# Thinning of cross-engine semaphore waits in the pair pipeline, and spreading of the group-norm statistics over four steps

A Trainium2 kernel in raw Bass, reviewed for correctness before it was run.

## The reference

~~~python
import numpy as np
import jax
import jax.numpy as jnp
def _softmax(x, axis=-1):
    return jax.nn.softmax(x, axis=axis)
def _gelu(x):
    return jax.nn.gelu(x, approximate=True)
def _silu(x):
    return jax.nn.silu(x)
def _sigmoid(x):
    return jax.nn.sigmoid(x)
def _layernorm(x, axis=-1, eps=1e-5):
    m = jnp.mean(x, axis=axis, keepdims=True)
    v = jnp.var(x, axis=axis, keepdims=True)
    return (x - m) / jnp.sqrt(v + eps)
def _scatter_add(tgt, idx, src, axis=0):
    return tgt.at[idx].add(src)
def _segment_sum(src, seg, n):
    return jax.ops.segment_sum(src, seg, n)
kernel_name = 'mk_conv_preact_d1_conv_nchw128_236278'
def setup_inputs(seed: int = 0):
    np.random.seed(seed)
    _w = jnp.asarray
    def _rec_inputs():
        import jax
        import jax.numpy as jnp
        _gk = jax.random.key(seed)
        x = -0.000125 + 0.9999 * jax.random.normal(jax.random.fold_in(_gk, 1), (16, 128, 256, 64), jnp.float32)
        return x
    x = _rec_inputs()
    def _L0_conv_setup():
        import jax, jax.numpy as jnp
        import numpy as np
        def _conv1x1_relu(x, w, b):
            y = jnp.einsum('oc,bchw->bohw', w, x) + b[None, :, None, None]
            return jax.nn.relu(y)
        key = jax.random.key(seed)
        ks = jax.random.split(key, 9)
        B, C, H, W = (16, 128, 256, 64)
        s = 1.0 / np.sqrt(C)
        return {'rep': jax.random.normal(ks[0], (B, C, H, W), jnp.float32), 'wq': jax.random.normal(ks[1], (C, C), jnp.float32) * s, 'bq': jax.random.normal(ks[2], (C,), jnp.float32) * 0.02, 'wk': jax.random.normal(ks[3], (C, C), jnp.float32) * s, 'bk': jax.random.normal(ks[4], (C,), jnp.float32) * 0.02, 'wv': jax.random.normal(ks[5], (C, C), jnp.float32) * s, 'bv': jax.random.normal(ks[6], (C,), jnp.float32) * 0.02, 'wfc': jax.random.normal(ks[7], (C, C), jnp.float32) * s, 'bfc': jax.random.normal(ks[8], (C,), jnp.float32) * 0.02}
    _L0_conv_all = _L0_conv_setup()
    _L0_conv_in = {k: v for k, v in _L0_conv_all.items() if k in ('wq', 'bq', 'wk', 'bk', 'wv', 'bv', 'wfc', 'bfc', )}
    del _L0_conv_all
    return {
        "x": x,
        "L0_conv_wq": _L0_conv_in["wq"],
        "L0_conv_bq": _L0_conv_in["bq"],
        "L0_conv_wk": _L0_conv_in["wk"],
        "L0_conv_bk": _L0_conv_in["bk"],
        "L0_conv_wv": _L0_conv_in["wv"],
        "L0_conv_bv": _L0_conv_in["bv"],
        "L0_conv_wfc": _L0_conv_in["wfc"],
        "L0_conv_bfc": _L0_conv_in["bfc"],
    }
def reference(x, L0_conv_wq, L0_conv_bq, L0_conv_wk, L0_conv_bk, L0_conv_wv, L0_conv_bv, L0_conv_wfc, L0_conv_bfc):
    import jax
    import jax.numpy as jnp
    def _L0_conv_ref(rep, wq, bq, wk, bk, wv, bv, wfc, bfc):
        import jax, jax.numpy as jnp
        import numpy as np
        def _conv1x1_relu(x, w, b):
            y = jnp.einsum('oc,bchw->bohw', w, x) + b[None, :, None, None]
            return jax.nn.relu(y)
        C = rep.shape[1]
        q = _conv1x1_relu(rep, wq, bq).transpose(0, 3, 2, 1)
        k = _conv1x1_relu(rep, wk, bk).transpose(0, 3, 2, 1)
        v = _conv1x1_relu(rep, wv, bv).transpose(0, 3, 2, 1)
        attn = jnp.einsum('bwhc,bwgc->bwhg', q, k) / jnp.sqrt(jnp.asarray(C, q.dtype))
        attn = jax.nn.softmax(attn, axis=-1)
        out = jnp.einsum('bwhg,bwgc->bwhc', attn, v)
        out = out.transpose(0, 3, 2, 1)
        return _conv1x1_relu(out, wfc, bfc)
    def _gn(v, G=32, eps=1e-5):
        B_, C_, H_, W_ = v.shape
        g = v.reshape(B_, G, C_ // G, H_, W_)
        m = jnp.mean(g, axis=(2, 3, 4), keepdims=True)
        s = jnp.var(g, axis=(2, 3, 4), keepdims=True)
        return ((g - m) / jnp.sqrt(s + eps)).reshape(v.shape)
    def _ln_c(v, eps=1e-6):
        m = jnp.mean(v, axis=1, keepdims=True)
        s = jnp.var(v, axis=1, keepdims=True)
        return (v - m) / jnp.sqrt(s + eps)
    def _ln_t(v, eps=1e-5):
        m = jnp.mean(v, axis=-1, keepdims=True)
        s = jnp.var(v, axis=-1, keepdims=True)
        return (v - m) / jnp.sqrt(s + eps)
    def _to_tokens(v):
        B_, C_, H_, W_ = v.shape
        return v.reshape(B_, C_, H_ * W_).transpose(0, 2, 1)
    def _from_tokens(t, like):
        B_, C_, H_, W_ = like.shape
        return t.transpose(0, 2, 1).reshape(B_, C_, H_, W_)
    x = x + _L0_conv_ref(_gn(x), L0_conv_wq, L0_conv_bq, L0_conv_wk, L0_conv_bk, L0_conv_wv, L0_conv_bv, L0_conv_wfc, L0_conv_bfc)
    return x
_drawn_inputs = setup_inputs
def setup_inputs(seed=0):
    import zlib
    import numpy as np
    out = dict(_drawn_inputs(seed))
    spreads = {}
    factors = {'L0_conv_wq': 3.861,
     'L0_conv_bq': 8.0,
     'L0_conv_wk': 3.132,
     'L0_conv_bk': 8.0,
     'L0_conv_bv': 7.481,
     'L0_conv_bfc': 3.952}
    for name, (base, spread) in spreads.items():
        noise = np.random.default_rng([zlib.crc32(name.encode()), seed]).standard_normal(out[name].shape)
        drawn = base * np.exp(spread * noise) if base else spread * noise
        out[name] = jnp.asarray(drawn.astype(out[name].dtype))
    for name, factor in factors.items():
        out[name] = (out[name] * factor).astype(out[name].dtype)
    return out
~~~

## The kernel before

This version passed the check below.

~~~python
from contextlib import ExitStack
import concourse.bass as bass
from concourse import mybir
F32 = mybir.dt.float32
F16 = mybir.dt.float16
ALU = mybir.AluOpType
ACT = mybir.ActivationFunctionType
AX = mybir.AxisListType
PAIR = 2
CHUNKS = 8
LEAD = 3
GROUPS = 32
EPS = 1e-5
def build(nc, x, wq, bq, wk, bk, wv, bv, wfc, bfc, out):
    B, C, H, W = x.shape
    PAIRS = W // PAIR
    N = B * PAIRS
    HW = H * W
    COLS = PAIR * H
    HALVES = H // 128
    GC = C // GROUPS
    CHUNK = HW // CHUNKS
    PIECE = 512
    PIECES = HW // PIECE
    PER_CHUNK = CHUNK // PIECE
    SCALE = float(C) ** -0.5
    assert C == 128 and H == 256 and COLS == 512 and B % 2 == 0 and PAIRS == 32
    x_dram = x.rearrange("b c h w -> b c (h w)")
    out_dram = out.rearrange("b c h w -> b c (h w)")
    with ExitStack() as ctx:
        def sb(name, shape, dt=F32):
            return ctx.enter_context(nc.sbuf_tensor(name, shape, dt))
        def bank(name):
            return ctx.enter_context(nc.psum_tensor(name, [128, 512], F32))
        def sem(name):
            return ctx.enter_context(nc.semaphore(name))
        X = [sb(f"x_sample{n}", [C, HW]) for n in range(2)]
        Xhw = [t[:, :].rearrange("c (h w) -> c h w", w=W) for t in X]
        xn = [sb(f"xn{n}", [C, COLS]) for n in range(2)]
        x_hi = [sb(f"x_hi{n}", [C, COLS], F16) for n in range(2)]
        x_lo = [sb(f"x_lo{n}", [C, COLS], F16) for n in range(2)]
        q32, k32 = sb("q32", [C, COLS]), sb("k32", [C, COLS])
        q_hi, q_lo = sb("q_hi", [C, COLS], F16), sb("q_lo", [C, COLS], F16)
        k_hi, k_lo = sb("k_hi", [C, COLS], F16), sb("k_lo", [C, COLS], F16)
        v_sb = [sb(f"v{n}", [128, PAIR, HALVES, C]) for n in range(2)]
        probs = [[sb(f"probs{n}_w{w}", [128, HALVES, H]) for w in range(PAIR)] for n in range(2)]
        probsT = [sb(f"probsT_w{w}", [128, HALVES, H]) for w in range(PAIR)]
        negmax = [sb(f"negmax_w{w}", [128, HALVES]) for w in range(PAIR)]
        sums = [sb(f"sums_w{w}", [128, HALVES]) for w in range(PAIR)]
        rsum = [sb(f"rsum_w{w}", [128, HALVES]) for w in range(PAIR)]
        o_hi, o_lo = sb("o_hi", [C, COLS], F16), sb("o_lo", [C, COLS], F16)
        y = sb("y", [C, COLS])
        ident = sb("ident", [128, 128])
        w_raw = sb("w_raw", [128, 4, C])
        wT_hi, wT_lo = sb("wT_hi", [C, 4, C], F16), sb("wT_lo", [C, 4, C], F16)
        b_raw = sb("b_raw", [C, 4])
        bq_scaled = sb("bq_scaled", [C, 1])
        bv_row = sb("bv_row", [1, C])
        minus_one = sb("minus_one", [1, 128])
        neg_bv = sb("neg_bv", [128, PAIR * HALVES, C])
        pieces = sb("pieces", [C, PIECES, 6])
        stat = sb("stat", [C, 32])
        statT, spreadT = sb("statT", [C, 32]), sb("spreadT", [C, 32])
        groupT = sb("groupT", [C, 32 // GC])
        group = sb("group", [C, 32])
        group_sq = sb("group_sq", [C, 32])
        var_eps = sb("var_eps", [C, 1])
        minus_half = sb("minus_half", [C, 1])
        mean_g = sb("mean_g", [C, 1])
        rstd_g = sb("rstd_g", [C, 1])
        q_ps, k_ps, vf_ps, o_ps = bank("q_ps"), bank("k_ps"), bank("vf_ps"), bank("o_ps")
        s_ps = [bank(f"s_ps{w}") for w in range(PAIR)]
        t_ps = [bank(f"t_ps{w}") for w in range(PAIR)]
        params_in = sem("params_in")
        loaded = [[sem(f"loaded{n}_{c}") for c in range(CHUNKS)] for n in range(2)]
        stored = [sem(f"stored{c}") for c in range(CHUNKS)]
        ident_done, wT_in_psum, wT_split, setup_vec = sem("ident_done"), sem("wT_in_psum"), sem("wT_split"), sem("setup_vec")
        xn_done, x_hi_done, x_lo_done = sem("xn_done"), sem("x_hi_done"), sem("x_lo_done")
        q_in_psum, k_in_psum, v_in_psum = sem("q_in_psum"), sem("k_in_psum"), sem("v_in_psum")
        q32_done, k32_done, v_done = sem("q32_done"), sem("k32_done"), sem("v_done")
        q_hi_done, q_lo_done, k_hi_done, k_lo_done = sem("q_hi_done"), sem("q_lo_done"), sem("k_hi_done"), sem("k_lo_done")
        s_in_psum = [sem(f"s_in_psum_w{w}") for w in range(PAIR)]
        max_done = [sem(f"max_done_w{w}") for w in range(PAIR)]
        exp_done = [sem(f"exp_done_w{w}") for w in range(PAIR)]
        rsum_done = [sem(f"rsum_done_w{w}") for w in range(PAIR)]
        probs_done = [sem(f"probs_done_w{w}") for w in range(PAIR)]
        t_in_psum = [sem(f"t_in_psum_w{w}") for w in range(PAIR)]
        probsT_done = [sem(f"probsT_done_w{w}") for w in range(PAIR)]
        o_in_psum, o_hi_done, o_lo_done = sem("o_in_psum"), sem("o_hi_done"), sem("o_lo_done")
        f_in_psum, y_done, res_done = sem("f_in_psum"), sem("y_done"), sem("res_done")
        pieces_done = sem("pieces_done")
        stat_chain, var_done, rstd_done = sem("stat_chain"), sem("var_done"), sem("rstd_done")
        def live(j):
            return not isinstance(j, int) or 0 <= j < N
        def wait(eng, semaphore, value):
            if not isinstance(value, int) or value > 0:
                eng.wait_ge(semaphore, value)
        def steps(eng, step, first, last):
            lo, hi = max(first, LEAD), min(last, N - LEAD - 1)
            hi -= (hi - lo + 1) % 2
            for i in range(first, lo):
                step(i, i % 2)
            with_loop = hi >= lo
            if with_loop:
                with eng.Fori(lo, hi, 2) as i:
                    step(i, lo % 2)
                    step(i + 1, (lo + 1) % 2)
            for i in range(hi + 1 if with_loop else lo, last + 1):
                step(i, i % 2)
        block = ctx.enter_context(nc.Block())
        @block.sync
        def _(sp):
            for c in range(CHUNKS):
                sp.dma_start(X[0][:, c * CHUNK:(c + 1) * CHUNK],
                             x_dram[0, :, c * CHUNK:(c + 1) * CHUNK]).then_inc(loaded[0][c], 16)
                if c == 0:
                    for n, w_dram in enumerate((wq, wk, wv, wfc)):
                        sp.dma_start(w_raw[:, n, :], w_dram).then_inc(params_in, 16)
                    for n, b_dram in enumerate((bq, bk, bv, bfc)):
                        sp.dma_start(b_raw[:, n:n + 1], b_dram.rearrange("(c a) -> c a", a=1)).then_inc(params_in, 16)
                    sp.dma_start(bv_row[:, :], bv.rearrange("(a c) -> a c", a=1)).then_inc(params_in, 16)
            for c in range(CHUNKS):
                sp.dma_start(X[1][:, c * CHUNK:(c + 1) * CHUNK],
                             x_dram[1, :, c * CHUNK:(c + 1) * CHUNK]).then_inc(loaded[1][c], 16)
            def store(s, buf, c):
                sp.dma_start(out_dram[s, :, c * CHUNK:(c + 1) * CHUNK],
                             X[buf][:, c * CHUNK:(c + 1) * CHUNK]).then_inc(stored[c], 16)
            def load(s, buf, c):
                sp.wait_ge(stored[c], (s - 1) * 16)
                sp.dma_start(X[buf][:, c * CHUNK:(c + 1) * CHUNK],
                             x_dram[s, :, c * CHUNK:(c + 1) * CHUNK]).then_inc(loaded[buf][c], 16)
            with sp.Fori(0, B - 3, 2) as s0:
                for buf in range(2):
                    s = s0 + buf
                    sp.wait_ge(res_done, (s + 1) * PAIRS)
                    for c in range(CHUNKS + 1):
                        if c < CHUNKS:
                            store(s, buf, c)
                        if c > 0:
                            load(s + 2, buf, c - 1)
            for s in (B - 2, B - 1):
                sp.wait_ge(res_done, (s + 1) * PAIRS)
                for c in range(CHUNKS):
                    store(s, s % 2, c)
            for c in range(CHUNKS):
                sp.wait_ge(stored[c], B * 16)
        @block.tensor
        def _(pe):
            def product(psum, pairs):
                for n, (stationary, moving) in enumerate(pairs):
                    last = nc.tensor.matmul(psum, stationary, moving, start=(n == 0), stop=(n == len(pairs) - 1))
                return last
            def step(i, par):
                nxt = 1 - par
                if live(i):
                    wait(pe, x_lo_done, i + 1)
                    wait(pe, x_hi_done, i + 1)
                    wait(pe, y_done, i - 2)
                    wait(pe, v_done, i)
                    for t in range(PAIR * HALVES):
                        tok = slice(t * 128, (t + 1) * 128)
                        last = product(vf_ps[:, t * C:(t + 1) * C],
                                       [(x_hi[par][:, tok], wT_hi[:, 2, :]), (x_hi[par][:, tok], wT_lo[:, 2, :]),
                                        (x_lo[par][:, tok], wT_hi[:, 2, :])])
                    last.then_inc(v_in_psum, 1)
                    wait(pe, q_hi_done, i + 1)
                    wait(pe, k_hi_done, i + 1)
                    wait(pe, q_lo_done, i + 1)
                    wait(pe, k_lo_done, i + 1)
                    for w in range(PAIR):
                        wait(pe, exp_done[w], i)
                        for a in range(HALVES):
                            rows = slice(w * H + a * 128, w * H + (a + 1) * 128)
                            keys = slice(w * H, (w + 1) * H)
                            last = product(s_ps[w][:, a * H:(a + 1) * H],
                                           [(q_hi[:, rows], k_hi[:, keys]), (q_hi[:, rows], k_lo[:, keys]),
                                            (q_lo[:, rows], k_hi[:, keys])])
                        last.then_inc(s_in_psum[w], 1)
                if live(i + 1):
                    wait(pe, x_hi_done, i + 2)
                    wait(pe, x_lo_done, i + 2)
                    for m, psum, read, ready in ((0, q_ps, q32_done, q_in_psum), (1, k_ps, k32_done, k_in_psum)):
                        wait(pe, read, i + 1)
                        product(psum[:, :], [(wT_hi[:, m, :], x_hi[nxt][:, :]), (wT_lo[:, m, :], x_hi[nxt][:, :]),
                                             (wT_hi[:, m, :], x_lo[nxt][:, :])]).then_inc(ready, 1)
                if live(i - 1):
                    for w in range(PAIR):
                        wait(pe, probs_done[w], i)
                        wait(pe, probsT_done[w], i - 1)
                        for a in range(HALVES):
                            for b in range(HALVES):
                                last = nc.tensor.transpose(t_ps[w][:, b * H + a * 128:b * H + (a + 1) * 128],
                                                           probs[nxt][w][:, a, b * 128:(b + 1) * 128], ident[:, :])
                        last.then_inc(t_in_psum[w], 1)
                if live(i - 2):
                    wait(pe, o_hi_done, i - 1)
                    wait(pe, o_lo_done, i - 1)
                    wait(pe, v_done, min(i + 1, N) if isinstance(i, int) else i + 1)
                    wait(pe, y_done, i - 2)
                    product(vf_ps[:, :], [(wT_hi[:, 3, :], o_hi[:, :]), (wT_lo[:, 3, :], o_hi[:, :]),
                                          (wT_hi[:, 3, :], o_lo[:, :])]).then_inc(f_in_psum, 1)
                if live(i - 1):
                    wait(pe, o_hi_done, i - 1)
                    wait(pe, o_lo_done, i - 1)
                    wait(pe, v_done, i)
                    for w in range(PAIR):
                        wait(pe, probsT_done[w], i)
                        last = product(o_ps[:, w * H:(w + 1) * H],
                                       [(v_sb[nxt][:, w, b, :], probsT[w][:, b, :]) for b in range(HALVES)])
                    last.then_inc(o_in_psum, 1)
            pe.wait_ge(ident_done, 2)
            pe.wait_ge(params_in, 9 * 16)
            for n in range(4):
                last = nc.tensor.transpose(q_ps[:, n * C:(n + 1) * C], w_raw[:, n, :], ident[:, :])
            last.then_inc(wT_in_psum, 1)
            pe.wait_ge(setup_vec, 1)
            nc.tensor.matmul(k_ps[:, 0:C], minus_one[:, :], bv_row[:, :], start=True, stop=True).then_inc(wT_in_psum, 1)
            pe.wait_ge(wT_split, 4)
            steps(pe, step, -1, N + 1)
        @block.scalar
        def _(act):
            def softmax_exp(j, par, w):
                wait(act, max_done[w], j + 1)
                wait(act, t_in_psum[w], j - 1)
                wait(act, probs_done[w], j)
                for a in range(HALVES):
                    last = nc.scalar.activation(probs[par][w][:, a, :], s_ps[w][:, a * H:(a + 1) * H], ACT.Exp,
                                                bias=negmax[w][:, a:a + 1], accum_out=sums[w][:, a:a + 1])
                last.then_inc(exp_done[w], 1)
            def step(i, par):
                nxt = 1 - par
                if live(i - 1):
                    softmax_exp(i - 1, nxt, 1)
                if live(i + 2):
                    wait(act, xn_done, i + 3)
                    wait(act, v_in_psum, i + 1)
                    nc.scalar.activation(x_hi[par][:, :], xn[par][:, :], ACT.Copy).then_inc(x_hi_done, 1)
                if live(i - 2):
                    wait(act, o_in_psum, i - 1)
                    wait(act, f_in_psum, i - 2)
                    wait(act, o_lo_done, i - 2)
                    nc.scalar.activation(o_hi[:, :], o_ps[:, :], ACT.Identity,
                                         bias=b_raw[:, 2:3]).then_inc(o_hi_done, 1)
                if live(i + 1):
                    wait(act, q_in_psum, i + 2)
                    wait(act, q_lo_done, i + 1)
                    nc.scalar.activation(q32[:, :], q_ps[:, :], ACT.Relu, bias=bq_scaled[:, :],
                                         scale=SCALE).then_inc(q32_done, 1)
                    wait(act, k_in_psum, i + 2)
                    wait(act, k_lo_done, i + 1)
                    nc.scalar.activation(k32[:, :], k_ps[:, :], ACT.Relu, bias=b_raw[:, 1:2]).then_inc(k32_done, 1)
                if live(i - 1):
                    wait(act, t_in_psum[0], i)
                    wait(act, o_in_psum, i - 1)
                    nc.scalar.activation(probsT[0][:, :, :], t_ps[0][:, :].rearrange("p (b h) -> p b h", h=H),
                                         ACT.Copy).then_inc(probsT_done[0], 1)
                if live(i + 1):
                    wait(act, q32_done, i + 2)
                    wait(act, s_in_psum[1], i + 1)
                    nc.scalar.activation(q_hi[:, :], q32[:, :], ACT.Copy).then_inc(q_hi_done, 1)
                if live(i):
                    softmax_exp(i, par, 0)
                if live(i - 2):
                    wait(act, f_in_psum, i - 1)
                    wait(act, res_done, i - 2)
                    nc.scalar.activation(y[:, :], vf_ps[:, :], ACT.Relu, bias=b_raw[:, 3:4]).then_inc(y_done, 1)
            act.wait_ge(params_in, 9 * 16)
            act.wait_ge(setup_vec, 2)
            steps(act, step, -2, N + 1)
        @block.gpsimd
        def _(pool):
            def rstd(s):
                pool.wait_ge(var_done, s + 1)
                nc.gpsimd.tensor_tensor(rstd_g[:, :], var_eps[:, :], minus_half[:, :], ALU.pow).then_inc(rstd_done, 1)
            def step(i, par):
                nxt = 1 - par
                if live(i - 1):
                    wait(pool, rsum_done[1], i)
                    nc.gpsimd.tensor_tensor(
                        probs[nxt][1][:, :, :], probs[nxt][1][:, :, :],
                        rsum[1][:, :].rearrange("p (a o) -> p a o", o=1).to_broadcast([128, HALVES, H]),
                        ALU.mult).then_inc(probs_done[1], 1)
                if live(i + 2):
                    wait(pool, x_hi_done, i + 3)
                    nc.gpsimd.tensor_tensor(x_lo[par][:, :], xn[par][:, :], x_hi[par][:, :],
                                            ALU.subtract).then_inc(x_lo_done, 1)
                if live(i + 1):
                    wait(pool, k_hi_done, i + 2)
                    nc.gpsimd.tensor_tensor(k_lo[:, :], k32[:, :], k_hi[:, :], ALU.subtract).then_inc(k_lo_done, 1)
                    wait(pool, q_hi_done, i + 2)
                    nc.gpsimd.tensor_tensor(q_lo[:, :], q32[:, :], q_hi[:, :], ALU.subtract).then_inc(q_lo_done, 1)
            nc.gpsimd.memset(ident[:, :], 0.0).then_inc(ident_done, 1)
            pool.wait_ge(ident_done, 1)
            nc.gpsimd.affine_select(out=ident[:, :], in_=ident[:, :], compare_op=ALU.not_equal, fill=1.0, base=0,
                                    pattern=[[-1, 128]], channel_multiplier=1).then_inc(ident_done, 1)
            pool.wait_ge(setup_vec, 1)
            rstd(0)
            steps(pool, step, -2, PAIRS - LEAD - 1)
            with pool.Fori(1, B) as s:
                rstd(s)
                with pool.Fori(0, PAIRS - 1, 2) as p:
                    step(s * PAIRS + p - LEAD, 1)
                    step(s * PAIRS + p - LEAD + 1, 0)
            for i in range(N - LEAD, N + 1):
                step(i, i % 2)
        @block.vector
        def _(dve):
            def measure(buf, n):
                return nc.vector.bn_stats(pieces[:, n, :], X[buf][:, bass.ds(n * PIECE, PIECE)])
            def chained(s, n, instruction):
                instruction.then_inc(stat_chain, 1)
                dve.wait_ge(stat_chain, s * CHAIN + n)
            CHAIN = 12
            def spread(s, n, source, result):
                chained(s, n, nc.vector.transpose(statT[:, :], source))
                chained(s, n + 1, nc.vector.tensor_reduce(groupT[:, :], statT[:, :].rearrange("p (g c) -> p g c", c=GC),
                                                          AX.X, ALU.add))
                chained(s, n + 2, nc.vector.tensor_scalar(
                    spreadT[:, :].rearrange("p (g c) -> p g c", c=GC),
                    groupT[:, :].rearrange("p (g a) -> p g a", a=1).to_broadcast([C, 32 // GC, GC]),
                    1.0 / GC, None, ALU.mult))
                chained(s, n + 3, nc.vector.transpose(result, spreadT[:, :]))
            def finish_statistics(s):
                dve.wait_ge(pieces_done, s + 1)
                nc.vector.memset(stat[:, 2:32], 0.0)
                chained(s, 1, nc.vector.bn_aggr(stat[:, 0:2], pieces[:, :, :].rearrange("p n k -> p (n k)")))
                spread(s, 2, stat[:, :], group[:, :])
                chained(s, 6, nc.vector.tensor_tensor(stat[:, 2:3], stat[:, 0:1], group[:, 0:1], ALU.subtract))
                chained(s, 7, nc.vector.tensor_tensor(stat[:, 3:4], stat[:, 2:3], stat[:, 2:3], ALU.mult))
                spread(s, 8, stat[:, :], group_sq[:, :])
                chained(s, 12, nc.vector.tensor_copy(mean_g[:, :], group[:, 0:1]))
                nc.vector.tensor_scalar(var_eps[:, :], group[:, 1:2], group_sq[:, 3:4], EPS,
                                        ALU.add, ALU.add).then_inc(var_done, 1)
            def step(i, par, buf, p, measured=None):
                nxt = 1 - par
                static = isinstance(p, int)
                if live(i - 1):
                    wait(dve, exp_done[0], i)
                    nc.vector.reciprocal(rsum[0][:, :], sums[0][:, :]).then_inc(rsum_done[0], 1)
                    wait(dve, rsum_done[0], i)
                    for a in range(HALVES):
                        last = nc.vector.tensor_scalar(probs[nxt][0][:, a, :], probs[nxt][0][:, a, :],
                                                       rsum[0][:, a:a + 1], None, ALU.mult)
                    last.then_inc(probs_done[0], 1)
                if live(i):
                    wait(dve, v_in_psum, i + 1)
                    wait(dve, o_in_psum, i - 1)
                    nc.vector.tensor_tensor(v_sb[par][:, :, :, :].rearrange("p w b c -> p (w b c)"), vf_ps[:, :],
                                            neg_bv[:, :, :].rearrange("p n c -> p (n c)"),
                                            ALU.max).then_inc(v_done, 1)
                if live(i - 1):
                    wait(dve, exp_done[1], i)
                    wait(dve, probs_done[1], i - 1)
                    nc.vector.reciprocal(rsum[1][:, :], sums[1][:, :]).then_inc(rsum_done[1], 1)
                if live(i):
                    for w in range(PAIR):
                        wait(dve, s_in_psum[w], i + 1)
                        wait(dve, exp_done[w], i)
                        nc.vector.tensor_reduce(negmax[w][:, :], s_ps[w][:, :].rearrange("p (a g) -> p a g", g=H),
                                                AX.X, ALU.max, negate=True).then_inc(max_done[w], 1)
                if live(i - 2):
                    wait(dve, o_hi_done, i - 1)
                    wait(dve, f_in_psum, i - 2)
                    nc.vector.scalar_tensor_tensor(o_lo[:, :], o_ps[:, :], b_raw[:, 2:3], o_hi[:, :],
                                                   ALU.add, ALU.subtract).then_inc(o_lo_done, 1)
                if live(i + LEAD):
                    ahead = static and p + LEAD >= PAIRS
                    col = (p + LEAD - PAIRS if ahead else p + LEAD) * PAIR
                    wait(dve, x_lo_done, i + 2)
                    nc.vector.tensor_scalar(xn[nxt][:, :].rearrange("c (w h) -> c h w", h=H),
                                            Xhw[1 - buf if ahead else buf][:, :, bass.ds(col, PAIR)],
                                            mean_g[:, :], rstd_g[:, :], ALU.subtract, ALU.mult).then_inc(xn_done, 1)
                if live(i + 1):
                    wait(dve, k32_done, i + 2)
                    wait(dve, s_in_psum[1], i + 1)
                    nc.vector.tensor_copy(k_hi[:, :], k32[:, :]).then_inc(k_hi_done, 1)
                if live(i - 1):
                    wait(dve, t_in_psum[1], i)
                    wait(dve, o_in_psum, i - 1)
                    nc.vector.tensor_copy(probsT[1][:, :, :], t_ps[1][:, :].rearrange("p (b h) -> p b h", h=H)
                                          ).then_inc(probsT_done[1], 1)
                if live(i - 3):
                    behind = static and p < 3
                    col = (p - 3 + PAIRS if behind else p - 3) * PAIR
                    place = Xhw[1 - buf if behind else buf][:, :, bass.ds(col, PAIR)]
                    wait(dve, y_done, i - 2)
                    nc.vector.tensor_tensor(place, place, y[:, :].rearrange("c (w h) -> c h w", h=H),
                                            ALU.add).then_inc(res_done, 1)
                if measured:
                    chunk, loads, numbers, last_of_sample = measured
                    dve.wait_ge(loaded[1 - buf][chunk], loads * 16)
                    for n in numbers:
                        last = measure(1 - buf, n)
                    if last_of_sample:
                        last.then_inc(pieces_done, 1)
            def sample(s, buf, loads):
                base = s * PAIRS
                for p in range(0, 3):
                    step(base + p, p % 2, buf, p)
                plain, one, two = range(3, 5), range(5, 21), range(21, 29)
                if loads is None:
                    with dve.Fori(3, 28, 2) as p:
                        step(base + p, 1, buf, p)
                        step(base + p + 1, 0, buf, p + 1)
                else:
                    for p in plain:
                        step(base + p, p % 2, buf, p)
                    slow = len(one) // PER_CHUNK
                    for chunk in range(slow):
                        p0 = one[0] + chunk * PER_CHUNK
                        with dve.Fori(p0, p0 + PER_CHUNK - 1, 2) as p:
                            step(base + p, 1, buf, p, (chunk, loads, [p - one[0]], False))
                            step(base + p + 1, 0, buf, p + 1, (chunk, loads, [p + 1 - one[0]], False))
                    for p in two:
                        k = slow * PER_CHUNK + 2 * (p - two[0])
                        step(base + p, p % 2, buf, p, (k // PER_CHUNK, loads, [k, k + 1], k + 2 == PIECES))
                    finish_statistics(s + 1)
                for p in range(29, 32):
                    if loads is None:
                        step(N - PAIRS + p, p % 2, buf, p)
                    else:
                        if p == PAIRS - LEAD:
                            dve.wait_ge(rstd_done, s + 2)
                        step(base + p, p % 2, buf, p)
            nc.vector.memset(minus_one[:, :], -1.0)
            nc.vector.memset(minus_half[:, :], -0.5).then_inc(setup_vec, 1)
            dve.wait_ge(params_in, 9 * 16)
            dve.wait_ge(setup_vec, 1)
            nc.vector.tensor_scalar(bq_scaled[:, :], b_raw[:, 0:1], SCALE, None, ALU.mult).then_inc(setup_vec, 1)
            dve.wait_ge(wT_in_psum, 2)
            nc.vector.tensor_copy(wT_hi[:, :, :].rearrange("p n c -> p (n c)"), q_ps[:, :]).then_inc(wT_split, 1)
            nc.vector.tensor_copy(neg_bv[:, 0, :], k_ps[:, 0:C]).then_inc(wT_split, 1)
            dve.wait_ge(wT_split, 2)
            nc.vector.tensor_tensor(wT_lo[:, :, :].rearrange("p n c -> p (n c)"), q_ps[:, :],
                                    wT_hi[:, :, :].rearrange("p n c -> p (n c)"), ALU.subtract).then_inc(wT_split, 1)
            for n in range(1, PAIR * HALVES):
                last = nc.vector.tensor_copy(neg_bv[:, n, :], neg_bv[:, 0, :])
            last.then_inc(wT_split, 1)
            for chunk in range(CHUNKS):
                dve.wait_ge(loaded[0][chunk], 16)
                for n in range(chunk * PER_CHUNK, (chunk + 1) * PER_CHUNK):
                    last = measure(0, n)
            last.then_inc(pieces_done, 1)
            finish_statistics(0)
            dve.wait_ge(rstd_done, 1)
            for i in range(-LEAD, 0):
                step(i, i % 2, 0, i)
            sample(0, 0, 1)
            with dve.Fori(1, B // 2) as r:
                sample(2 * r - 1, 1, r + 1)
                sample(2 * r, 0, r + 1)
            sample(B - 1, 1, None)
            for i in range(N, N + 3):
                step(i, i % 2, 0, i - N)
_INS = ["x", "L0_conv_wq", "L0_conv_bq", "L0_conv_wk", "L0_conv_bk", "L0_conv_wv", "L0_conv_bv",
        "L0_conv_wfc", "L0_conv_bfc"]
def kernel(**inputs):
    import numpy as np
    import concourse.bacc as bacc
    from concourse.bass_utils import run_bass_kernel_spmd
    nc = bacc.Bacc("TRN2", target_bir_lowering=False, num_devices=1)
    arrays, args = {}, []
    for name in _INS:
        a = np.ascontiguousarray(inputs[name])
        arrays[f"in_{name}"] = a
        args.append(nc.dram_tensor(f"in_{name}", a.shape, mybir.dt.from_np(a.dtype), kind="ExternalInput").ap())
    shape = inputs["x"].shape
    out = nc.dram_tensor("out_x", shape, F32, kind="ExternalOutput").ap()
    build(nc, *args, out)
    r = run_bass_kernel_spmd(nc, [arrays], core_ids=[0])
    return r.results[0]["out_x"]
~~~

## The change

The kernel runs GroupNorm, per-column attention and a residual as a hand-synchronised pipeline over 512 column pairs on five engines. The change drops waits that other waits already imply through chains of semaphores, so that each engine's sequencer spends less time on them, and it keeps some explicit waits only at the first and last steps. It also measures the next sample earlier. The closing statistics are split into `aggregate`, `group_means`, `squared_distances` and `take_mean`, one after each of steps 25 to 28, so that the vector engine no longer stalls in one long serial chain.

~~~diff
--- before.py
+++ after.py
@@ -152,22 +152,17 @@
                 return last
             def step(i, par):
                 nxt = 1 - par
                 if live(i):
-                    wait(pe, x_lo_done, i + 1)
-                    wait(pe, x_hi_done, i + 1)
                     wait(pe, y_done, i - 2)
-                    wait(pe, v_done, i)
                     for t in range(PAIR * HALVES):
                         tok = slice(t * 128, (t + 1) * 128)
                         last = product(vf_ps[:, t * C:(t + 1) * C],
                                        [(x_hi[par][:, tok], wT_hi[:, 2, :]), (x_hi[par][:, tok], wT_lo[:, 2, :]),
                                         (x_lo[par][:, tok], wT_hi[:, 2, :])])
                     last.then_inc(v_in_psum, 1)
-                    wait(pe, q_hi_done, i + 1)
-                    wait(pe, k_hi_done, i + 1)
+                    wait(pe, k_lo_done, i + 1)
                     wait(pe, q_lo_done, i + 1)
-                    wait(pe, k_lo_done, i + 1)
                     for w in range(PAIR):
                         wait(pe, exp_done[w], i)
                         for a in range(HALVES):
                             rows = slice(w * H + a * 128, w * H + (a + 1) * 128)
@@ -176,34 +171,28 @@
                                            [(q_hi[:, rows], k_hi[:, keys]), (q_hi[:, rows], k_lo[:, keys]),
                                             (q_lo[:, rows], k_hi[:, keys])])
                         last.then_inc(s_in_psum[w], 1)
                 if live(i + 1):
-                    wait(pe, x_hi_done, i + 2)
                     wait(pe, x_lo_done, i + 2)
-                    for m, psum, read, ready in ((0, q_ps, q32_done, q_in_psum), (1, k_ps, k32_done, k_in_psum)):
-                        wait(pe, read, i + 1)
+                    for m, psum, ready in ((0, q_ps, q_in_psum), (1, k_ps, k_in_psum)):
                         product(psum[:, :], [(wT_hi[:, m, :], x_hi[nxt][:, :]), (wT_lo[:, m, :], x_hi[nxt][:, :]),
                                              (wT_hi[:, m, :], x_lo[nxt][:, :])]).then_inc(ready, 1)
                 if live(i - 1):
                     for w in range(PAIR):
                         wait(pe, probs_done[w], i)
-                        wait(pe, probsT_done[w], i - 1)
                         for a in range(HALVES):
                             for b in range(HALVES):
                                 last = nc.tensor.transpose(t_ps[w][:, b * H + a * 128:b * H + (a + 1) * 128],
                                                            probs[nxt][w][:, a, b * 128:(b + 1) * 128], ident[:, :])
                         last.then_inc(t_in_psum[w], 1)
                 if live(i - 2):
-                    wait(pe, o_hi_done, i - 1)
                     wait(pe, o_lo_done, i - 1)
                     wait(pe, v_done, min(i + 1, N) if isinstance(i, int) else i + 1)
-                    wait(pe, y_done, i - 2)
                     product(vf_ps[:, :], [(wT_hi[:, 3, :], o_hi[:, :]), (wT_lo[:, 3, :], o_hi[:, :]),
                                           (wT_hi[:, 3, :], o_lo[:, :])]).then_inc(f_in_psum, 1)
                 if live(i - 1):
-                    wait(pe, o_hi_done, i - 1)
-                    wait(pe, o_lo_done, i - 1)
-                    wait(pe, v_done, i)
+                    if not live(i - 2) or not live(i):
+                        wait(pe, v_done, i)
                     for w in range(PAIR):
                         wait(pe, probsT_done[w], i)
                         last = product(o_ps[:, w * H:(w + 1) * H],
                                        [(v_sb[nxt][:, w, b, :], probsT[w][:, b, :]) for b in range(HALVES)])
@@ -220,10 +209,8 @@
         @block.scalar
         def _(act):
             def softmax_exp(j, par, w):
                 wait(act, max_done[w], j + 1)
-                wait(act, t_in_psum[w], j - 1)
-                wait(act, probs_done[w], j)
                 for a in range(HALVES):
                     last = nc.scalar.activation(probs[par][w][:, a, :], s_ps[w][:, a * H:(a + 1) * H], ACT.Exp,
                                                 bias=negmax[w][:, a:a + 1], accum_out=sums[w][:, a:a + 1])
                 last.then_inc(exp_done[w], 1)
@@ -235,29 +222,23 @@
                     wait(act, xn_done, i + 3)
                     wait(act, v_in_psum, i + 1)
                     nc.scalar.activation(x_hi[par][:, :], xn[par][:, :], ACT.Copy).then_inc(x_hi_done, 1)
                 if live(i - 2):
-                    wait(act, o_in_psum, i - 1)
-                    wait(act, f_in_psum, i - 2)
-                    wait(act, o_lo_done, i - 2)
+                    wait(act, v_in_psum if live(i) else o_in_psum, i + 1 if live(i) else i - 1)
                     nc.scalar.activation(o_hi[:, :], o_ps[:, :], ACT.Identity,
                                          bias=b_raw[:, 2:3]).then_inc(o_hi_done, 1)
                 if live(i + 1):
                     wait(act, q_in_psum, i + 2)
-                    wait(act, q_lo_done, i + 1)
                     nc.scalar.activation(q32[:, :], q_ps[:, :], ACT.Relu, bias=bq_scaled[:, :],
                                          scale=SCALE).then_inc(q32_done, 1)
                     wait(act, k_in_psum, i + 2)
-                    wait(act, k_lo_done, i + 1)
                     nc.scalar.activation(k32[:, :], k_ps[:, :], ACT.Relu, bias=b_raw[:, 1:2]).then_inc(k32_done, 1)
                 if live(i - 1):
                     wait(act, t_in_psum[0], i)
-                    wait(act, o_in_psum, i - 1)
                     nc.scalar.activation(probsT[0][:, :, :], t_ps[0][:, :].rearrange("p (b h) -> p b h", h=H),
                                          ACT.Copy).then_inc(probsT_done[0], 1)
                 if live(i + 1):
                     wait(act, q32_done, i + 2)
-                    wait(act, s_in_psum[1], i + 1)
                     nc.scalar.activation(q_hi[:, :], q32[:, :], ACT.Copy).then_inc(q_hi_done, 1)
                 if live(i):
                     softmax_exp(i, par, 0)
                 if live(i - 2):
@@ -319,19 +300,23 @@
                     spreadT[:, :].rearrange("p (g c) -> p g c", c=GC),
                     groupT[:, :].rearrange("p (g a) -> p g a", a=1).to_broadcast([C, 32 // GC, GC]),
                     1.0 / GC, None, ALU.mult))
                 chained(s, n + 3, nc.vector.transpose(result, spreadT[:, :]))
-            def finish_statistics(s):
+            def aggregate(s):
                 dve.wait_ge(pieces_done, s + 1)
                 nc.vector.memset(stat[:, 2:32], 0.0)
                 chained(s, 1, nc.vector.bn_aggr(stat[:, 0:2], pieces[:, :, :].rearrange("p n k -> p (n k)")))
+            def group_means(s):
                 spread(s, 2, stat[:, :], group[:, :])
+            def squared_distances(s):
                 chained(s, 6, nc.vector.tensor_tensor(stat[:, 2:3], stat[:, 0:1], group[:, 0:1], ALU.subtract))
                 chained(s, 7, nc.vector.tensor_tensor(stat[:, 3:4], stat[:, 2:3], stat[:, 2:3], ALU.mult))
                 spread(s, 8, stat[:, :], group_sq[:, :])
-                chained(s, 12, nc.vector.tensor_copy(mean_g[:, :], group[:, 0:1]))
                 nc.vector.tensor_scalar(var_eps[:, :], group[:, 1:2], group_sq[:, 3:4], EPS,
                                         ALU.add, ALU.add).then_inc(var_done, 1)
+            def take_mean(s):
+                chained(s, 12, nc.vector.tensor_copy(mean_g[:, :], group[:, 0:1]))
+            statistics = (aggregate, group_means, squared_distances, take_mean)
             def step(i, par, buf, p, measured=None):
                 nxt = 1 - par
                 static = isinstance(p, int)
                 if live(i - 1):
@@ -343,25 +328,21 @@
                                                        rsum[0][:, a:a + 1], None, ALU.mult)
                     last.then_inc(probs_done[0], 1)
                 if live(i):
                     wait(dve, v_in_psum, i + 1)
-                    wait(dve, o_in_psum, i - 1)
                     nc.vector.tensor_tensor(v_sb[par][:, :, :, :].rearrange("p w b c -> p (w b c)"), vf_ps[:, :],
                                             neg_bv[:, :, :].rearrange("p n c -> p (n c)"),
                                             ALU.max).then_inc(v_done, 1)
                 if live(i - 1):
                     wait(dve, exp_done[1], i)
-                    wait(dve, probs_done[1], i - 1)
                     nc.vector.reciprocal(rsum[1][:, :], sums[1][:, :]).then_inc(rsum_done[1], 1)
                 if live(i):
                     for w in range(PAIR):
                         wait(dve, s_in_psum[w], i + 1)
-                        wait(dve, exp_done[w], i)
                         nc.vector.tensor_reduce(negmax[w][:, :], s_ps[w][:, :].rearrange("p (a g) -> p a g", g=H),
                                                 AX.X, ALU.max, negate=True).then_inc(max_done[w], 1)
                 if live(i - 2):
                     wait(dve, o_hi_done, i - 1)
-                    wait(dve, f_in_psum, i - 2)
                     nc.vector.scalar_tensor_tensor(o_lo[:, :], o_ps[:, :], b_raw[:, 2:3], o_hi[:, :],
                                                    ALU.add, ALU.subtract).then_inc(o_lo_done, 1)
                 if live(i + LEAD):
                     ahead = static and p + LEAD >= PAIRS
@@ -371,20 +352,19 @@
                                             Xhw[1 - buf if ahead else buf][:, :, bass.ds(col, PAIR)],
                                             mean_g[:, :], rstd_g[:, :], ALU.subtract, ALU.mult).then_inc(xn_done, 1)
                 if live(i + 1):
                     wait(dve, k32_done, i + 2)
-                    wait(dve, s_in_psum[1], i + 1)
                     nc.vector.tensor_copy(k_hi[:, :], k32[:, :]).then_inc(k_hi_done, 1)
                 if live(i - 1):
                     wait(dve, t_in_psum[1], i)
-                    wait(dve, o_in_psum, i - 1)
                     nc.vector.tensor_copy(probsT[1][:, :, :], t_ps[1][:, :].rearrange("p (b h) -> p b h", h=H)
                                           ).then_inc(probsT_done[1], 1)
                 if live(i - 3):
                     behind = static and p < 3
                     col = (p - 3 + PAIRS if behind else p - 3) * PAIR
                     place = Xhw[1 - buf if behind else buf][:, :, bass.ds(col, PAIR)]
-                    wait(dve, y_done, i - 2)
+                    if not live(i - 1):
+                        wait(dve, y_done, i - 2)
                     nc.vector.tensor_tensor(place, place, y[:, :].rearrange("c (w h) -> c h w", h=H),
                                             ALU.add).then_inc(res_done, 1)
                 if measured:
                     chunk, loads, numbers, last_of_sample = measured
@@ -396,9 +376,9 @@
             def sample(s, buf, loads):
                 base = s * PAIRS
                 for p in range(0, 3):
                     step(base + p, p % 2, buf, p)
-                plain, one, two = range(3, 5), range(5, 21), range(21, 29)
+                plain, one, two, rest = range(3, 5), range(5, 13), range(13, 25), range(25, 29)
                 if loads is None:
                     with dve.Fori(3, 28, 2) as p:
                         step(base + p, 1, buf, p)
                         step(base + p + 1, 0, buf, p + 1)
@@ -413,9 +393,11 @@
                             step(base + p + 1, 0, buf, p + 1, (chunk, loads, [p + 1 - one[0]], False))
                     for p in two:
                         k = slow * PER_CHUNK + 2 * (p - two[0])
                         step(base + p, p % 2, buf, p, (k // PER_CHUNK, loads, [k, k + 1], k + 2 == PIECES))
-                    finish_statistics(s + 1)
+                    for p, part in zip(rest, statistics):
+                        step(base + p, p % 2, buf, p)
+                        part(s + 1)
                 for p in range(29, 32):
                     if loads is None:
                         step(N - PAIRS + p, p % 2, buf, p)
                     else:
@@ -440,9 +422,10 @@
                 dve.wait_ge(loaded[0][chunk], 16)
                 for n in range(chunk * PER_CHUNK, (chunk + 1) * PER_CHUNK):
                     last = measure(0, n)
             last.then_inc(pieces_done, 1)
-            finish_statistics(0)
+            for part in statistics:
+                part(0)
             dve.wait_ge(rstd_done, 1)
             for i in range(-LEAD, 0):
                 step(i, i % 2, 0, i)
             sample(0, 0, 1)
~~~

## The check

The check is the build for the chip, then a run in the instruction-level simulator with its race detector on. The run must end, and the outputs must be finite and agree with the reference within bounds. The ways it can end:

A. it passes
B. a data race: two accesses to the same memory (SBUF, PSUM or DRAM) that nothing orders, a PSUM bank conflict among them
C. a semaphore race: a wait that different increments can meet, or an increment or clear that is not ordered with a wait and can change what the wait sees
D. deadlock or hang: instructions wait on each other for ever, whether the build finds the cycle, the simulator stops, or the run times out
E. NaN or inf turns up in an output or on the way
F. wrong values: finite, but they differ from the reference by more than the check allows
G. a read of memory that was never written or still holds another tile's data, or an access out of bounds
H. the build refuses the kernel: no space, an operand or instruction that the hardware rules do not allow, or a check of the builder such as low-precision accumulation
I. the chip stops the program with an error

## The review, before the run

Each removed wait needs a remaining chain of semaphores, in the steady state and at the ends, where `live()` removes whole blocks and `wait()` drops values of zero or less.

**Statistics.**
- Pieces: `one` covers 8 pieces (2 chunks of 4) and `two` covers 12×2 = 24, so 32 in all. The last is k = 30 at p = 24, before `aggregate` at 25.
- `stat_chain` still gets 12 increments per sample, in order 1 to 12.
- `var_done` now fires after step 27, while step 28 still reads the old `rstd_g`. Pool reaches `rstd(s)` only after its own step 28, which waits `k_hi_done` for a copy that the vector engine issues after that step's `xn`. Safe.
- `mean_g` changes after step 28, and step 29 is the first to need the new value. Safe.

**Removed waits that stay implied.**
- `q_ps`/`k_ps`, `q32`/`k32`: PE waits `k_lo_done` and `q_lo_done` ≥ i+1 before the next projections, which covers the readers. `q_in_psum` carries this to ACT.
- `q_hi`, `k_hi`: `q_in_psum`/`k_in_psum` ≥ i+2 come after the score matmuls of pair i.
- `probs`, `sums`: `max_done` follows the score matmuls, which follow the transposes of pair j-2; the reciprocal precedes the max on the vector engine.
- `negmax`: `exp_done[0]` and `exp_done[1]` are waited earlier in the same step.
- `rsum[1]`: `v_in_psum` follows PE's `probs_done[1]` wait. At i = N, `exp_done[1]` reaches it through ACT's `f_in_psum` wait.
- `t_ps`: `probsT_done` was waited in the previous step's output product. `probsT`: `t_in_psum` ≥ i follows that product.
- `o_hi`, `o_lo`, `o_ps`: `v_in_psum` ≥ i+1 follows the previous step's output and final products; `o_in_psum` replaces it at i ≥ N.
- `y`: `exp_done[1]` ≥ i follows ACT's step i-1, and the explicit wait remains for i > N.
- `v_sb`: the RAW is covered by the final product's `v_done`, and the i = 1 edge has its own wait.

**`vf_ps`, the doubtful bank.** PE writes it twice per step: the V product of pair i and the final product of pair i-2. The vector engine reads the V product into `v_sb` and increments `v_done`; ACT reads the final product into `y`. The V product of pair i must not start before the vector engine has read pair i-1, so it needs `v_done` ≥ i. The deleted `wait(pe, v_done, i)` said this.

- i ≥ 3: the final product in step i-1 waits `v_done` ≥ i. Covered.
- i = 2: PE step 1 waits `probs_done[1]` ≥ 1. Pool increments it after `rsum_done[1]`, which the vector engine issues in step 1 after reading V of pair 1. Covered.
- i = 1: PE step 0 has no transposes (`live(-1)` is false), no final product and no output product. Its waits are `k_lo_done` ≥ 1, `q_lo_done` ≥ 1 and `x_lo_done` ≥ 2; `exp_done` ≥ 0 is skipped. In step 1, `wait(pe, y_done, i - 2)` has value -1 and is skipped too.

What those three waits reach on the vector engine: `k_lo_done` ≥ 1 reaches `k_hi` of pair 0, written in its step -1. `x_lo_done` ≥ 2 reaches `xn` of pair 1, written in step -2. The read of `vf_ps` for pair 0 is in step 0, later than both. PE's first wait that depends on step 0 is `k_lo_done` ≥ 2 or `exp_done` ≥ 1, both after V of pair 1 has been written.

So PE's write of pair 1 into `vf_ps` and the vector engine's read of pair 0 from the same bank are unordered. The new guard `if not live(i - 2) or not live(i):` protects only the output product, later in step 1. In practice the read probably ends first, since 12 score and 6 projection matmuls intervene, so values would look right. A detector that follows semaphore order should still report it.

**Deadlock.** ACT's new `v_in_psum` wait at N-2 and N-1 depends only on ACT's earlier `y` and other work of earlier steps. No cycle. Shapes, dtypes and numerics are unchanged.

Least trusted: the V product's `if live(i):` block on PE at i = 1.

Chances: A 11%, B 83%, C 2%, D 1%, E 0.5%, F 1%, G 0.5%, H 0.5%, I 0.5%.

Forecast: B.

## The result

The version failed with a data race.

~~~text
PsumBankConflict: PSUM bank conflict (core 0): PE WRITE(vf_ps) and the earlier DVE READ(vf_ps) both use PSUM bank 2, partitions 0-31, and nothing orders them: the earlier instruction is DVE instruction #60 and engine PE is only synchronized with DVE instructions through #59. Two engines may not access one 2048-byte PSUM bank within the same 32-partition quadrant at the same time, reads included and whether or not their bytes overlap (here partitions 0-127 on DVE and 0-127 on PE): the bank is one single-ported RAM per partition and the hardware does not arbitrate. On trn2 the NEFF runs to completion and NRT reports TRAINIUM_NC_ERROR_TYPE_PSUM_COLLISION (NRT_EXEC_COMPLETED_WITH_ERR, code 1004), a colliding read can return corrupted data and a colliding Activation or DVE write is mostly dropped; measured for every pairing of a PE write, an Activation read or write and a DVE read or write in one block, clean across quadrants and across banks. Order the two with a semaphore wait, or put them on different banks. (neuron-cc's scheduler fences such pairs, in a pass concourse does not run; Tile serializes the accesses to each PSUM bank.)
Prior Instruction I-1204 : DVE TensorTensor wait:S[v_in_psum]>=1 out=[dt.float32@v0_set:[[512, 128], [1, 512]]] in=[dt.float32@vf_ps_set:[[512, 128], [1, 512]], dt.float32@neg_bv_set:[[512, 128], [1, 512]]] op=AluOpType.max  update:S[v_done]++1
Current Instruction I-353 :  PE Matmult out=[dt.float32@vf_ps_set:[[512, 128], [1, 128]]] in=[dt.float16@wT_hi_set+256:[[512, 128], [1, 128]], dt.float16@x_hi1_set:[[512, 128], [1, 128]]] start_tensor_calc=True stop_tensor_calc=False tile_size=(128, 128) tile_position=(0, 0) 
~~~

## The repair

A later version passed the same check. Against the failing version:

~~~diff
--- before.py
+++ after.py
@@ -153,6 +153,8 @@
             def step(i, par):
                 nxt = 1 - par
                 if live(i):
+                    if isinstance(i, int) and i < 2:
+                        wait(pe, v_done, i)
                     wait(pe, y_done, i - 2)
                     for t in range(PAIR * HALVES):
                         tok = slice(t * 128, (t + 1) * 128)
@@ -311,11 +313,12 @@
                 chained(s, 6, nc.vector.tensor_tensor(stat[:, 2:3], stat[:, 0:1], group[:, 0:1], ALU.subtract))
                 chained(s, 7, nc.vector.tensor_tensor(stat[:, 3:4], stat[:, 2:3], stat[:, 2:3], ALU.mult))
                 spread(s, 8, stat[:, :], group_sq[:, :])
+            def hand_over(s):
+                wait(dve, xn_done, s * PAIRS)
+                chained(s, 12, nc.vector.tensor_copy(mean_g[:, :], group[:, 0:1]))
                 nc.vector.tensor_scalar(var_eps[:, :], group[:, 1:2], group_sq[:, 3:4], EPS,
                                         ALU.add, ALU.add).then_inc(var_done, 1)
-            def take_mean(s):
-                chained(s, 12, nc.vector.tensor_copy(mean_g[:, :], group[:, 0:1]))
-            statistics = (aggregate, group_means, squared_distances, take_mean)
+            statistics = (aggregate, group_means, squared_distances, hand_over)
             def step(i, par, buf, p, measured=None):
                 nxt = 1 - par
                 static = isinstance(p, int)
~~~

## Which parts matter

Each of these was run through the same check:

- only the part of the repair at lines 156 to 156 (from `wait(pe, y_done, i - 2)`) of the failing version: failed with a data race ("RaceCondition: Single-core race (core 0) / WRITE(mean_g) without proper synchronization with prior op READ(mean_g) which is DVE instruction #439, but this WRITE is only synchronized with DVE instructions through #435. / Prior Instruction I-1947 : DVE TensorScalarPtr wait:S[x_lo_done]>=30 out=[dt.float32@xn1_set:[[512, 128], [1, 256], [256, 2]]] in=[dt.float32@x_sample0_set+62:[[16384, 128], [64, 256], [1, 2]], dt.float32@mean_g_set:[[1, 128], [1, 1]], dt.float32@rstd_g_set:[[1, 128], [1, 1]]] op0=AluOpType.subtract reverse0=False op1=AluOpType.mult rever")
- only the part of the repair at lines 314 to 318 (from `nc.vector.tensor_scalar(var_eps[:, :], group[:, 1:2], group_sq[:, 3:4]`) of the failing version: failed with a data race, as before

## Why

**The reported fault.** The change deleted `wait(pe, v_done, i)` from the V block of PE's `step`. In most steps another wait implies it. In step 1 nothing does.

The tool's operands fix the pair numbers. The PE matmul reads `x_hi1` and `wT_hi_set+256`, which is the V product of pair 1 (`par` = 1, weight index 2). The DVE instruction writes `v0` and waits `v_in_psum` ≥ 1, which is the V read of pair 0.

In PE step 0, `live(-1)` and `live(-2)` are false, so the transposes, the final product and the output product are absent. The semaphores PE has waited on before V of pair 1 that depend on earlier pair work are `k_lo_done` ≥ 1, `q_lo_done` ≥ 1 and `x_lo_done` ≥ 2. `exp_done` ≥ 0 and, in step 1, `y_done` ≥ -1 are skipped by `wait()`.

Through Pool, `k_lo_done` ≥ 1 reaches the `k_hi` copy, the last DVE instruction of step -1. The first DVE instruction of step 0 is the V read, since the block before it needs `live(i - 1)`. This matches the message: the read is #60 and PE is synchronized through #59. The bank is then written by PE and read by DVE with no order.

For i = 2 the wait on `probs_done[1]` in step 1 supplies the order. From i = 3 the `v_done` wait of the final product does.

**A second fault behind the first.** With only the PE line repaired, the check stops at a write of `mean_g` after DVE read #439. That read waits `x_lo_done` ≥ 30, so i + 2 = 30 and it is the `xn` instruction of step 28.

`take_mean(1)` comes after step 28, but the last `stat_chain` wait before it is in `squared_distances(1)`, after step 27. The later waits of step 28 do not reach `xn`:
- `k32_done` ≥ 30 follows ACT's `xn_done` ≥ 31, which is step 27's `xn`.
- `t_in_psum[1]` ≥ 28 goes back through `probs_done[1]` to the `rsum[1]` reciprocal of step 28.

In code order that reciprocal is four instructions before `xn`, which fits "only synchronized with DVE instructions through #435". In the old version the whole statistics chain ran after step 28, so its waits covered the read.

**The repair.** Both parts are needed: each alone failed with a data race, and the two together passed.
- `if isinstance(i, int) and i < 2:` with `wait(pe, v_done, i)` acts only at i = 1, since the value 0 is skipped. It makes PE wait for the read to finish, which is a cure.
- `wait(dve, xn_done, s * PAIRS)` gives the missing order. For s = 1 the value is 32, and `xn` of step 28 is the 32nd increment. For s = 0 it is skipped.

Moving `var_eps` from `squared_distances` into `hand_over` looks incidental. Pool reaches `rstd(1)` only after its step 28, whose `k_hi_done` ≥ 30 wait follows that step's `xn`, so `rstd_g` was already ordered. The wait without the move was not run, so the runs do not settle this. The part-run of lines 314 to 318 prints no message beyond "as before"; by the code, the `vf_ps` conflict is still there.

## On a chip

For `vf_ps` the Trainium skill's page "PSUM — Partial Sum Buffer" and the tool message say that a PE write overlapping a VectorE read in one bank and quadrant raises status 1004 and can corrupt the read; here 12 score and 6 projection matmuls stand between, so harm depends on timing that no run shows. For `mean_g`, reader and writer are both on the vector engine's in-order queue with three instructions between them, and nothing shown measures harm from such a write after a read.

## The review in hindsight

The review named the reported fault. The deciding step was to walk PE step 0 with `live()` evaluated, list the three waits that remain, and find that the furthest DVE instruction they reach is `k_hi` of step -1. The tool's #59 and #60 agree.

It has one real flaw. It closed the second race with "`mean_g` changes after step 28, and step 29 is the first to need the new value. Safe." That asks when the new value is needed and not whether the old value's last read is ordered before the overwrite. It took program order on one engine as enough, in a kernel that puts explicit semaphore waits between dependent vector instructions.

The code would have shown it. The copy in `take_mean` has no `stat_chain` wait between it and step 28. ACT's `xn_done` ≥ 31 stops one short of the 32nd `xn`.

The neighbouring check of `rstd_g` did trace the old value's reader through `k_hi_done`. The same question put to `mean_g` would have found the gap.

## What to carry to other kernels

When waits are removed because others imply them, derive the implication again for each of the first and last trips, where guarded blocks vanish and waits of zero or less are skipped. When a serial chain is cut up and interleaved with other work, check each write against the last read of the old value as well as against its next use. Same-engine order did not satisfy this race detector. A first race can hide a second, so a repair needs the full check again.
